# A change to a kernel

A Trainium2 kernel in raw Bass. Each change is traced through the code before it is run; then its result is given, and at the end why.

## The kernel

This version passes the check below. Lines that stand in the diff are not repeated here, as marked.

~~~python
from contextlib import ExitStack
import concourse.bass as bass
from concourse import mybir
F32 = mybir.dt.float32
F32R = mybir.dt.float32r
U32 = mybir.dt.uint32
ALU = mybir.AluOpType
ACT = mybir.ActivationFunctionType
AX_X = mybir.AxisListType.X
P = 128
EULER = 2.718281828459045
EPS_TOPK = 1e-08
EPS_NORM = 1e-08
def build(nc, x, cond, gate_w, gate_b, time_w, time_b, ew1, eb1, ew2, eb2, sw1, sb1, sw2, sb2, mod_w, out):
    B, L, D = x.shape
    E = gate_w.shape[1]
    H = sw1.shape[1]
    R = L // D
    RH = R // 2
    DC = D // P
    IC = D // P
    HC = H // P
    HALF = RH * D
    SLOTS = 2
    SEG = 3
    HEAD = L // 3
    WRIST = 2 * (L // 3)
    NOT_WRIST, NOT_HEAD = 1, 2
    GROUPS = 2 * B
    COEF = SLOTS * SEG + SEG * E
    AGG = 3
    assert HALF == 512 and B == 2 and E == 4 and DC == 2 and R == 4
    STEPS = GROUPS * (1 + SLOTS)
# ... lines 34 to 40 stand in the diff
        ends = [[0, -(-(HEAD - r) // R), -(-(WRIST - r) // R), D] for r in range(half * RH, half * RH + RH)]
        runs = []
        for s in range(SEG):
            spans = [(e[s], e[s + 1]) for e in ends]
            if len(set(spans)) == 1:
                runs.append((s, 0, RH, *spans[0]))
            else:
                runs += [(s, n, 1, *span) for n, span in enumerate(spans)]
        return runs
    with ExitStack() as ctx:
        def sb(name, shape, dt=F32):
            return ctx.enter_context(nc.sbuf_tensor(name, shape, dt))
        def sem(name):
            return ctx.enter_context(nc.semaphore(name))
        x_raw = sb("x_raw", [P, B, 2, IC, HALF])
        acc = sb("acc", [P, DC, GROUPS * HALF])
        x_hi = sb("x_hi", [P, DC, GROUPS * HALF], F32R)
        x_lo = sb("x_lo", [P, DC, GROUPS * HALF], F32R)
        gelu = sb("gelu", [P, G_RING, HALF])
        h_hi = sb("h_hi", [P, H_RING, HALF], F32R)
        h_lo = sb("h_lo", [P, H_RING, HALF], F32R)
        w1_raw = sb("w1_raw", [P, DC, H])
        w2_raw = sb("w2_raw", [P, HC, D])
        w1_hi = sb("w1_hi", [P, 2, DC, HC, P], F32R)
        w1_lo = sb("w1_lo", [P, 2, DC, HC, P], F32R)
        w2_hi = sb("w2_hi", [P, 2, HC, D], F32R)
        w2_lo = sb("w2_lo", [P, 2, HC, D], F32R)
# ... lines 68 to 76 stand in the diff
        time_b_sb = sb("time_b_sb", [B, 2 * E])
        cond_col = sb("cond_col", [P, DC, B])
        silu_t = sb("silu_t", [P, DC, B])
        silu_e = sb("silu_e", [P, DC, B])
        silu = sb("silu", [P, DC, B])
        base_e = sb("base_e", [P, E])
        lg = sb("lg", [B, 3 * E])
        lt = sb("lt", [B, 8, E])
        prob = sb("prob", [B, 8])
        top = sb("top", [B, 8])
        top_i = sb("top_i", [B, 8], U32)
        rt = sb("rt", [B, 8, SLOTS])
        ident2 = sb("ident2", [B, B])
        iota_e = sb("iota_e", [B, E])
        seg_mask = sb("seg_mask", [B, 2, E])
        coef_row = sb("coef_row", [B, COEF])
        coef_diag = sb("coef_diag", [B, B, COEF])
        coef = sb("coef", [P, B, COEF])
        bias_t = sb("bias_t", [P, B, SEG, E])
        bias_s = sb("bias_s", [P, DC, B, SEG])
        bias = sb("bias", [P, DC, B, SEG])
        mod_raw = sb("mod_raw", [P, DC, D])
        mod_y = sb("mod_y", [P, IC, B])
        mod_t = sb("mod_t", [P, B, IC, D])
        mod_hi = sb("mod_hi", [P, B, IC, D], F32R)
        mod_lo = sb("mod_lo", [P, B, IC, D], F32R)
        mod_sq = sb("mod_sq", [P, B, IC, D])
        norm_sq = sb("norm_sq", [P, B * DC])
        minus_half = sb("minus_half", [P, B * DC])
        minus_one = sb("minus_one", [B, 1])
        norm = sb("norm", [P, B * DC])
        rows = sb("rows", [P, IC, HALF])
        rows_hi = sb("rows_hi", [P, IC, HALF], F32R)
        rows_lo = sb("rows_lo", [P, IC, HALF], F32R)
        y = sb("y", [P, DC, HALF])
        ident = sb("ident", [P, P])
        ones = sb("ones", [P, P])
        hid = [ctx.enter_context(nc.psum_tensor(f"hid{n}", [P, HALF], F32)) for n in range(HID_RING)]
        mlp = [ctx.enter_context(nc.psum_tensor(f"mlp{n}", [P, HALF], F32)) for n in range(DC)]
        extra = [ctx.enter_context(nc.psum_tensor(f"extra{n}", [P, HALF], F32)) for n in range(2)]
        x_landed = [sem(f"x_landed{g}") for g in range(GROUPS)]
        w1_landed = sem("w1_landed")
        w2_landed = sem("w2_landed")
        b1_landed = [sem(f"b1_landed{n}") for n in range(LOADS)]
        cond_landed = sem("cond_landed")
        router_landed = sem("router_landed")
        b2_landed = sem("b2_landed")
        mod_landed = sem("mod_landed")
        pool_step = sem("pool_step")
        dve_step = sem("dve_step")
        consts_ready = sem("consts_ready")
        silu_exp_ready = sem("silu_exp_ready")
        silu_ready = sem("silu_ready")
        sw_hi_ready = sem("sw_hi_ready")
# ... lines 131 to 148 stand in the diff
        diag_ready = sem("diag_ready")
        mod_ready = sem("mod_ready")
        norm_sq_ready = sem("norm_sq_ready")
        norm_ready = sem("norm_ready")
        rows_copied = sem("rows_copied")
        rows_ready = sem("rows_ready")
        y_ready = sem("y_ready")
        stored = sem("stored")
        block = ctx.enter_context(nc.Block())
# ... lines 158 to 165 stand in the diff
        def span(g, dc=None):
            return slice(g * HALF, (g + 1) * HALF)
        w1_src = [sw1.rearrange("(c p) h -> p c h", p=P), ew1.rearrange("e (c p) h -> e p c h", p=P)]
        w2_src = [sw2.rearrange("(p j) d -> p j d", j=HC), ew2.rearrange("e (p j) d -> e p j d", j=HC)]
        b1_src = [sb1.rearrange("(p j) -> p j", j=HC), eb1.rearrange("e (p j) -> e p j", j=HC)]
        x_src = x.rearrange("b (c p f r) d -> b f p c (r d)", p=P, f=2, r=RH)
        out_dst = out.rearrange("b (c p f r) d -> b f p c (r d)", p=P, f=2, r=RH)
        @block.sync
        def _(sp):
# ... lines 175 to 191 stand in the diff
            for g in range(GROUPS):
                for oc in range(DC):
                    sp.wait_ge(y_ready, DC * g + oc + 1)
                    sp.dma_start(out_dst[g // 2, g % 2][:, oc], y[:, oc]).then_inc(stored, 16)
            sp.wait_ge(stored, 16 * DC * GROUPS)
        @block.gpsimd
        def _(pool):
            chain = [0]
            def link(ins):
                chain[0] += 1
# ... lines 202 to 224 stand in the diff
            g.memset(seg_mask[:, 0, NOT_HEAD:NOT_HEAD + 1], 0.0)
            g.memset(seg_mask[:, 1, NOT_WRIST:NOT_WRIST + 1], 0.0)
            g.memset(prob[:], -1.0).then_inc(consts_ready, 1)
            pool.wait_ge(consts_ready, 1)
            pool.wait_ge(cond_landed, 16 * B)
            link(g.tensor_scalar(silu_t[:], cond_col[:], -1.0, None, ALU.mult))
# ... lines 231 to 238 stand in the diff
            link(g.tensor_scalar(lt[:, 3], lt[:, 1], 1.0, None, ALU.add))
            link(g.tensor_tensor(lt[:, 4], lt[:, 0], lt[:, 3], ALU.mult))
            link(g.tensor_tensor(lt[:, 4], lt[:, 4], lt[:, 2], ALU.add))
            link(g.tensor_scalar(rt[:, 0, 0:1], lt[:, 4, 0:1], lt[:, 4, 1:2], lt[:, 4, 2:3], ALU.max, ALU.max))
            link(g.tensor_scalar(rt[:, 0, 0:1], rt[:, 0, 0:1], lt[:, 4, 3:4], None, ALU.max))
            link(g.tensor_scalar(lt[:, 5], lt[:, 4], rt[:, 0, 0:1], None, ALU.subtract))
            link(g.tensor_tensor(lt[:, 6], base_e[0:B, :], lt[:, 5], ALU.pow))
            link(g.tensor_tensor(rt[:, 7], lt[:, 6, 0:2], lt[:, 6, 2:4], ALU.add))
            link(g.tensor_tensor(rt[:, 0, 1:2], rt[:, 7, 0:1], rt[:, 7, 1:2], ALU.add))
            link(g.tensor_tensor(rt[:, 0, 0:1], rt[:, 0, 1:2], minus_one[:, 0:1], ALU.pow))
            g.tensor_scalar(prob[:, 0:E], lt[:, 6], rt[:, 0, 0:1], None, ALU.mult).then_inc(prob_ready, 1)
            pool.wait_ge(top_ready, 1)
            link(g.tensor_tensor(rt[:, 1, 0:1], top[:, 0:1], top[:, 1:2], ALU.add))
            link(g.tensor_scalar(rt[:, 1, 0:1], rt[:, 1, 0:1], EPS_TOPK, None, ALU.add))
            link(g.tensor_tensor(rt[:, 1, 1:2], rt[:, 1, 0:1], minus_one[:, 0:1], ALU.pow))
            link(g.tensor_scalar(rt[:, 2], top[:, 0:SLOTS], rt[:, 1, 1:2], None, ALU.mult))
            link(g.tensor_copy(rt[:, 3], top_i[:, 0:SLOTS]))
            link(g.tensor_scalar(rt[:, 4], rt[:, 3], float(NOT_HEAD), -1.0, ALU.is_equal, ALU.mult))
            link(g.tensor_scalar(rt[:, 5], rt[:, 3], float(NOT_WRIST), -1.0, ALU.is_equal, ALU.mult))
            link(g.tensor_scalar(rt[:, 4:6], rt[:, 4:6], 1.0, None, ALU.add))
            by_slot = coef_row[:, 0:SLOTS * SEG].rearrange("b (s g) -> b s g", g=SEG)
            by_expert = coef_row[:, SLOTS * SEG:].rearrange("b (g e) -> b g e", e=E)
            g.tensor_tensor(by_slot[:, :, 0], rt[:, 2], rt[:, 4], ALU.mult)
            g.tensor_tensor(by_slot[:, :, 1], rt[:, 2], rt[:, 5], ALU.mult)
            g.tensor_copy(by_slot[:, :, 2], rt[:, 2])
            for s in range(SLOTS):
                link(g.tensor_scalar(lt[:, s], iota_e[:], rt[:, 3, s:s + 1], rt[:, 2, s:s + 1],
                                     ALU.is_equal, ALU.mult))
            link(g.tensor_tensor(by_expert[:, 2], lt[:, 0], lt[:, 1], ALU.add))
            link(g.tensor_tensor(by_expert[:, 0], by_expert[:, 2], seg_mask[:, 0], ALU.mult))
            link(g.tensor_tensor(by_expert[:, 1], by_expert[:, 2], seg_mask[:, 1], ALU.mult))
            for b in range(B):
                last = g.tensor_scalar(coef_diag[:, b], coef_row[:], ident2[:, b:b + 1], None, ALU.mult)
            last.then_inc(diag_ready, 1)
            for n in range(1, LOADS):
                if n == 2:
# ... lines 275 to 281 stand in the diff
                for c in range(DC):
                    link(g.tensor_copy(w1_hi[:, u, c], src[:, c]))
                    g.tensor_tensor(w1_lo[:, u, c], src[:, c], w1_hi[:, u, c].bitcast(F32), ALU.subtract).then_inc(w1_ready, 1)
                pool.wait_ge(w2_landed, 16 * (n + 1))
                if n in LAST_STEP_OF_BUFFER:
                    pool.wait_ge(h_used, HC * LAST_STEP_OF_BUFFER[n])
                for c in range(2):
                    js = slice(c * HC // 2, (c + 1) * HC // 2)
                    link(g.tensor_copy(w2_hi[:, u, js], w2_raw[:, js]))
# ... lines 291 to 323 stand in the diff
                nc.scalar.activation(w2_hi[:, 0, js], w2_raw[:, js], ACT.Copy).then_inc(sw_hi_ready, 1)
            def extras(names):
                for name in names:
                    if name[0] == "x":
                        copy_x(int(name[1]))
                    elif name[0] == "T":
                        copy_rows(name)
            for t in range(STEPS):
                load = UNITS[t // 2][0]
                for j in range(HC):
                    n = HC * t + j
                    act.wait_ge(hidden_ready, n + 1)
                    if n >= G_RING:
                        act.wait_ge(h_ready, n - G_RING + 1)
                    if j == 0:
                        act.wait_ge(b1_landed[load], 16)
                    nc.scalar.activation(gelu[:, n % G_RING], hid[n % HID_RING][:], ACT.Gelu_apprx_tanh,
                                         bias=b1[:, load, j:j + 1]).then_inc(gelu_ready, 1)
                    extras(hooks(t, j))
            extras(TAIL)
        @block.vector
        def _(dve):
            chain = [0]
            def link(ins):
                chain[0] += 1
# ... lines 349 to 368 stand in the diff
                        if load == 0:
                            last = v.scalar_tensor_tensor(out=to, in0=of, scalar=bias[:, c, b, s:s + 1], in1=to,
                                                          op0=ALU.add, op1=ALU.add)
                        else:
# ... lines 373 to 388 stand in the diff
                        dve.wait_ge(coef_ready, 1)
                        dve.wait_ge(b2_landed, 16 * (1 + E))
                        for c in range(DC):
                            link(v.tensor_tensor(bias_t[:], coef[:, :, SLOTS * SEG:].rearrange("p b (g e) -> p b g e", e=E),
                                                 eb2_col[:, c, :].unsqueeze(1).unsqueeze(1).to_broadcast([P, B, SEG, E]), ALU.mult))
                            link(v.tensor_reduce(bias_s[:, c], bias_t[:], AX_X, ALU.add))
                            v.tensor_scalar(bias[:, c], bias_s[:, c], sb2_col[:, c:c + 1], None, ALU.add).then_inc(bias_ready, 1)
                    elif name == "modT":
                        dve.wait_ge(cond_landed, 16 * B)
                        link(v.tensor_scalar(mod_y[:], cond_col[:], float(D) ** -0.5, None, ALU.mult))
                        for b in range(B):
                            for c in range(IC):
                                v.tensor_scalar(mod_t[:, b, c], extra[0][:, c * D:(c + 1) * D], mod_y[:, c, b:b + 1],
                                                None, ALU.mult).then_inc(mod_scaled, 1)
                        dve.wait_ge(mod_scaled, B * IC)
                        v.tensor_tensor(mod_sq[:], mod_t[:], mod_t[:], ALU.mult).then_inc(mod_ready, 1)
                        v.tensor_copy(mod_hi[:], mod_t[:]).then_inc(mod_ready, 1)
                        dve.wait_ge(mod_ready, 2)
                        v.tensor_tensor(mod_lo[:], mod_t[:], mod_hi[:], ALU.subtract).then_inc(mod_ready, 1)
                    elif name == "normsq":
                        v.tensor_scalar(norm_sq[:], extra[0][:, 0:B * DC], EPS_NORM, None, ALU.add).then_inc(norm_sq_ready, 1)
                    elif name[0] == "T":
                        f = 2 * int(name[1]) + int(name[2])
                        for c in range(IC):
                            dve.wait_ge(rows_copied, IC * f + c + 1)
                            link(v.tensor_copy(rows_hi[:, c], rows[:, c]))
                            v.tensor_tensor(rows_lo[:, c], rows[:, c], rows_hi[:, c], ALU.subtract).then_inc(rows_ready, 1)
                    elif name[0] == "M":
# ... lines 417 to 441 stand in the diff
                    extras(["coef"])
                if t > 0:
                    add_step(t - 1)
                for j in range(HC):
                    n = HC * t + j
                    if n >= H_RING:
                        dve.wait_ge(h_used, n - H_RING + 1)
                    dve.wait_ge(gelu_ready, n + 1)
                    v.tensor_copy(h_hi[:, n % H_RING], gelu[:, n % G_RING]).then_inc(h_hi_ready, 1)
                    dve.wait_ge(h_hi_ready, n + 1)
# ... lines 452 to 457 stand in the diff
                        chain[0] += 1
                        dve.wait_ge(dve_step, chain[0])
                        v.max_index(top_i[:], top[:], prob[:]).then_inc(top_ready, 1)
            add_step(STEPS - 1)
# ... lines 462 to 473 stand in the diff
                if k == 0:
                    return
                was = USES[k - 1]
                if was[0] == "x":
                    pe.wait_ge(x_copied, DC * (int(was[1]) + 1))
                elif was[0] == "T":
                    pe.wait_ge(rows_copied, IC * (2 * int(was[1]) + int(was[2]) + 1))
                elif was[0] == "M":
                    pe.wait_ge(y_ready, DC * (2 * int(was[1]) + int(was[2]) + 1))
# ... lines 483 to 492 stand in the diff
                        pe.wait_ge(x_landed[grp], 16)
                        for c in range(DC):
                            for r in range(RH):
                                for i in range(IC):
# ... lines 497 to 523 stand in the diff
                    elif name == "coef":
                        pe.wait_ge(diag_ready, 1)
                        last = nc.tensor.matmul(extra[0][:, 0:B * COEF], ones[0:B, :],
                                                coef_diag[:].rearrange("b c k -> b (c k)"), start=True, stop=True)
                    elif name == "modT":
                        pe.wait_ge(mod_landed, 16)
                        for i in range(IC):
                            for o in range(DC):
                                k = i * D + o * P
                                last = nc.tensor.transpose(extra[0][:, k:k + P], mod_raw[:, o, i * P:(i + 1) * P], ident[:])
                    elif name == "normsq":
                        pe.wait_ge(mod_ready, 1)
                        for b in range(B):
                            for o in range(DC):
                                k = b * DC + o
                                for i in range(IC):
                                    last = nc.tensor.matmul(extra[0][:, k:k + 1], mod_sq[:, b, i, o * P:(o + 1) * P],
# ... lines 541 to 563 stand in the diff
                grp = 2 * b + t % 2
                u = load % 2
# ... lines 566 to 604 stand in the diff
        'L0_cond_sw2', 'L0_cond_sb2', 'L1_cond_weight']
_OUTS = [((2, 1024, 256), 'float32')]
def kernel(**inputs):
    import numpy as _np
    import concourse.bacc as _bacc
    from concourse import mybir as _mybir
    from concourse.bass_utils import run_bass_kernel_spmd as _run
    nc = _bacc.Bacc("TRN2", target_bir_lowering=False, num_devices=1)
    arrays, args = {}, []
    for name in _INS:
        a = _np.ascontiguousarray(inputs[name])
        arrays[f"in_{name}_dram"] = a
        args.append(nc.dram_tensor(f"in_{name}_dram", a.shape, _mybir.dt.from_np(a.dtype), kind="ExternalInput").ap())
    for i, (shape, dtype) in enumerate(_OUTS):
        dt = _mybir.dt.from_np(_np.dtype(dtype))
        args.append(nc.dram_tensor(f"out_{i}_dram", shape, dt, kind="ExternalOutput").ap())
    build(nc, *args)
    r = _run(nc, [arrays], core_ids=[0])
    return r.results[0]["out_0_dram"]
~~~

## The check

Each version is built for the chip and then run in the instruction-level simulator with its race detector on. The run must end, and the outputs must be finite and agree with the reference within bounds. A version can fail by a data race, a semaphore race, a deadlock, NaN or inf, wrong values, a read of memory that it has not written, or a refusal by the build. The simulator fills memory that was never written with NaN and refuses most reads of bytes that still belong to an earlier tile.

## Change 1, to the kernel above

~~~diff
--- before.py
+++ after.py
@@ -34,7 +34,7 @@
     LOADS = 1 + B * SLOTS
     H_RING, HID_RING, G_RING = 4, 4, 3
     LAG = 3
-    USES = ["x0", "x1", "agg", "logits", "coef", "x2", "x3", "modT", "normsq",
+    USES = ["x0", "x1", "x2", "x3", "logits", "coef", "modT", "normsq",
             "T00", "M00", "T01", "M01", "T10", "M10", "T11", "M11"]
     USE = {name: n for n, name in enumerate(USES)}
     def segments(half):
@@ -68,9 +68,11 @@
         b1 = sb("b1", [P, LOADS, HC])
         eb2_col = sb("eb2_col", [P, DC, E])
         sb2_col = sb("sb2_col", [P, DC])
-        agg_w = sb("agg_w", [P, R, IC, AGG])
-        agg_t = sb("agg_t", [P, R, IC])
-        gate_in = sb("gate_in", [P, AGG, DC, B])
+        RUNS = 3
+        run_sum = sb("run_sum", [P, SEG, DC, B, RUNS])
+        seg_sum = sb("seg_sum", [P, SEG, DC, B])
+        avg_w = sb("avg_w", [P, AGG, DC, E])
+        seg_w = sb("seg_w", [P, SEG, DC, E])
         gate_w_sb = sb("gate_w_sb", [P, AGG, DC, E])
         time_w_sb = sb("time_w_sb", [P, DC, 2 * E])
         gate_b_sb = sb("gate_b_sb", [B, E])
@@ -131,18 +133,24 @@
         w1_ready = sem("w1_ready")
         w2_ready = sem("w2_ready")
         x_copied = sem("x_copied")
-        x_ready = sem("x_ready")
+        x_ready = [sem(f"x_ready{g}") for g in range(GROUPS)]
+        sw1_landed = [sem(f"sw1_landed{c}") for c in range(DC)]
+        ident_ready = sem("ident_ready")
+        seg_w_ready = sem("seg_w_ready")
+        seg_sum_ready = sem("seg_sum_ready")
+        rows_in_psum = sem("rows_in_psum")
+        conv_ready = sem("conv_ready")
         hidden_ready = sem("hidden_ready")
         gelu_ready = sem("gelu_ready")
         h_hi_ready = sem("h_hi_ready")
         h_ready = sem("h_ready")
+        step_ready = sem("step_ready")
         h_used = sem("h_used")
         acc_ready = sem("acc_ready")
         extra_ready = sem("extra_ready")
         coef_ready = sem("coef_ready")
         bias_ready = sem("bias_ready")
         mod_scaled = sem("mod_scaled")
-        gate_in_ready = sem("gate_in_ready")
         logits_ready = sem("logits_ready")
         prob_ready = sem("prob_ready")
         top_ready = sem("top_ready")
@@ -158,8 +166,8 @@
         UNITS = [(0, 0), (0, 1)] + [(1 + b * SLOTS + s, b) for b in range(B) for s in range(SLOTS)]
         LAST_STEP_OF_BUFFER = {2: 4, 3: 6, 4: 8}
         def hooks(t, j):
-            return {(0, 1): ["x1"], (0, 3): ["agg"], (0, 5): ["logits"], (1, 0): ["coef"], (1, 5): ["x2"],
-                    (2, 4): ["x3"], (3, 2): ["modT"], (3, 6): ["normsq"],
+            return {(0, 0): ["x1"], (0, 1): ["x2", "sum0"], (0, 2): ["x3", "sum1"], (0, 3): ["sum2"],
+                    (0, 4): ["sum3"], (0, 5): ["logits"], (1, 0): ["coef"], (3, 2): ["modT"], (3, 6): ["normsq"],
                     (7, 2): ["T00"], (7, 6): ["M00"], (8, 2): ["T01"], (8, 6): ["M01"],
                     (11, 2): ["T10"], (11, 6): ["M10"]}.get((t, j), [])
         TAIL = ["T11", "M11"]
@@ -175,17 +183,29 @@
             def load_x(g):
                 sp.dma_start(x_raw[:, g // 2, g % 2], x_src[g // 2, g % 2]).then_inc(x_landed[g], 16)
             load_x(0)
-            sp.dma_start(w1_raw[:], w1_src[0]).then_inc(w1_landed, 16)
+            for c in range(DC):
+                sp.dma_start(w1_raw[:, c], w1_src[0][:, c]).then_inc(sw1_landed[c], 16)
+            sp.dma_start(b1[:, 0, :], b1_src[0]).then_inc(b1_landed[0], 16)
             sp.dma_start(w2_raw[:], w2_src[0]).then_inc(w2_landed, 16)
             for g in range(1, GROUPS):
                 load_x(g)
+            with nc.allow_non_contiguous_dma(reason="a few hundred numbers, onto partitions"):
+                for b in range(B):
+                    sp.dma_start(cond_col[:, :, b], cond[b].rearrange("(c p) -> p c", p=P)).then_inc(cond_landed, 16)
+                sp.dma_start(gate_w_sb[:], gate_w.rearrange("(a c p) e -> p a c e", a=AGG, p=P)).then_inc(router_landed, 16)
+                sp.dma_start(time_w_sb[:], time_w.rearrange("(c p) e -> p c e", p=P)).then_inc(router_landed, 16)
+                sp.dma_start(gate_b_sb[:], gate_b.rearrange("(a e) -> a e", a=1).to_broadcast([B, E])).then_inc(router_landed, 16)
+                sp.dma_start(time_b_sb[:], time_b.rearrange("(a e) -> a e", a=1).to_broadcast([B, 2 * E])).then_inc(router_landed, 16)
+                sp.dma_start(sb2_col[:], sb2.rearrange("(c p) -> p c", p=P)).then_inc(b2_landed, 16)
+                for e in range(E):
+                    sp.dma_start(eb2_col[:, :, e], eb2[e].rearrange("(c p) -> p c", p=P)).then_inc(b2_landed, 16)
             sp.dma_start(mod_raw[:], mod_w[0, :, :, 0].rearrange("(c p) i -> p c i", p=P)).then_inc(mod_landed, 16)
             sp.wait_ge(top_ready, 1)
             for n in range(1, LOADS):
                 b, s = (n - 1) // SLOTS, (n - 1) % SLOTS
                 e = sp.value_load(top_i[b:b + 1, s:s + 1], min_val=0, max_val=E - 1)
                 sp.dma_start(b1[:, n, :], b1_src[1][bass.ds(e, 1)].rearrange("e p j -> p (e j)")).then_inc(b1_landed[n], 16)
-                sp.wait_ge(w1_ready, 2 * n)
+                sp.wait_ge(w1_ready, 2 * DC + 2 * (n - 1))
                 sp.dma_start(w1_raw[:], w1_src[1][bass.ds(e, 1)].rearrange("e p c h -> p (e c) h")).then_inc(w1_landed, 16)
                 sp.wait_ge(w2_ready, 2 * n)
                 sp.dma_start(w2_raw[:], w2_src[1][bass.ds(e, 1)].rearrange("e p j d -> p (e j) d")).then_inc(w2_landed, 16)
@@ -202,23 +222,15 @@
                 ins.then_inc(pool_step, 1)
                 pool.wait_ge(pool_step, chain[0])
             g = nc.gpsimd
+            link(g.memset(ident[:], 0.0))
+            g.affine_select(out=ident[:], in_=ident[:], compare_op=ALU.not_equal, fill=1.0, base=0,
+                            pattern=[[-1, P]], channel_multiplier=1).then_inc(ident_ready, 1)
+            pool.wait_ge(ident_ready, 1)
             g.memset(ones[:], 1.0)
-            link(g.memset(ident[:], 0.0))
-            link(g.affine_select(out=ident[:], in_=ident[:], compare_op=ALU.not_equal, fill=1.0, base=0,
-                                 pattern=[[-1, P]], channel_multiplier=1))
             g.tensor_copy(ident2[:], ident[0:B, 0:B])
             g.memset(base_e[:], EULER)
             g.memset(minus_half[:], -0.5)
             g.memset(minus_one[:], -1.0)
-            token = dict(pattern=[[1, R], [P * R, IC]], channel_multiplier=R)
-            link(g.memset(agg_w[:, :, :, 0], 1.0 / L))
-            link(g.memset(agg_w[:, :, :, 1], 1.0 / (L - (WRIST - HEAD))))
-            link(g.affine_select(out=agg_t[:], in_=agg_w[:, :, :, 1], compare_op=ALU.is_ge, fill=0.0,
-                                 base=-WRIST, **token))
-            link(g.affine_select(out=agg_w[:, :, :, 2], in_=agg_w[:, :, :, 1], compare_op=ALU.is_ge, fill=0.0,
-                                 base=-HEAD, **token))
-            link(g.tensor_tensor(agg_w[:, :, :, 1], agg_w[:, :, :, 1], agg_w[:, :, :, 2], ALU.subtract))
-            link(g.tensor_tensor(agg_w[:, :, :, 1], agg_w[:, :, :, 1], agg_t[:], ALU.add))
             for e in range(E):
                 g.memset(iota_e[:, e:e + 1], float(e))
             link(g.memset(seg_mask[:], 1.0))
@@ -231,8 +243,19 @@
             flat = "p c b -> p (c b)"
             g.tensor_tensor(silu_e[:].rearrange(flat), base_e[:, 0:DC * B], silu_t[:].rearrange(flat),
                             ALU.pow).then_inc(silu_exp_ready, 1)
+            pool.wait_ge(router_landed, 64)
+            for a, tokens in enumerate((L, L - (WRIST - HEAD), L - HEAD)):
+                last = g.tensor_scalar(avg_w[:, a], gate_w_sb[:, a], 1.0 / tokens, None, ALU.mult)
+            link(last)
+            link(g.tensor_tensor(seg_w[:, 0], avg_w[:, 0], avg_w[:, 1], ALU.add))
+            g.tensor_tensor(seg_w[:, 1], avg_w[:, 0], avg_w[:, 2], ALU.add)
+            g.tensor_tensor(seg_w[:, 2], seg_w[:, 0], avg_w[:, 2], ALU.add).then_inc(seg_w_ready, 1)
+            for grp in range(1, GROUPS):
+                pool.wait_ge(x_copied, DC * (grp + 1))
+                for c in range(DC):
+                    g.tensor_tensor(x_lo[:, c, span(grp)], acc[:, c, span(grp)], x_hi[:, c, span(grp)],
+                                    ALU.subtract).then_inc(x_ready[grp], 1)
             pool.wait_ge(logits_ready, 1)
-            pool.wait_ge(router_landed, 64)
             link(g.tensor_tensor(lt[:, 0], lg[:, 0:E], gate_b_sb[:], ALU.add))
             link(g.tensor_tensor(lt[:, 1:3], lg[:, E:3 * E].rearrange("b (a e) -> b a e", a=2),
                                  time_b_sb[:].rearrange("b (a e) -> b a e", a=2), ALU.add))
@@ -275,7 +298,7 @@
                     pool.wait_ge(norm_sq_ready, 1)
                     g.tensor_tensor(norm[:], norm_sq[:], minus_half[:], ALU.pow).then_inc(norm_ready, 1)
                 u = n % 2
-                pool.wait_ge(w1_landed, 16 * (n + 1))
+                pool.wait_ge(w1_landed, 16 * n)
                 if n in LAST_STEP_OF_BUFFER:
                     pool.wait_ge(hidden_ready, HC * LAST_STEP_OF_BUFFER[n])
                 src = w1_raw[:].rearrange("p c (m j) -> p c j m", j=HC)
@@ -291,33 +314,23 @@
                     g.tensor_tensor(w2_lo[:, u, js], w2_raw[:, js], w2_hi[:, u, js].bitcast(F32), ALU.subtract).then_inc(w2_ready, 1)
         @block.scalar
         def _(act):
-            with nc.allow_non_contiguous_dma(reason="a few hundred numbers, onto partitions"):
-                for b in range(B):
-                    act.dma_start(cond_col[:, :, b], cond[b].rearrange("(c p) -> p c", p=P)).then_inc(cond_landed, 16)
-                act.dma_start(b1[:, 0, :], b1_src[0]).then_inc(b1_landed[0], 16)
-                act.dma_start(gate_w_sb[:], gate_w.rearrange("(a c p) e -> p a c e", a=AGG, p=P)).then_inc(router_landed, 16)
-                act.dma_start(time_w_sb[:], time_w.rearrange("(c p) e -> p c e", p=P)).then_inc(router_landed, 16)
-                act.dma_start(gate_b_sb[:], gate_b.rearrange("(a e) -> a e", a=1).to_broadcast([B, E])).then_inc(router_landed, 16)
-                act.dma_start(time_b_sb[:], time_b.rearrange("(a e) -> a e", a=1).to_broadcast([B, 2 * E])).then_inc(router_landed, 16)
-                act.dma_start(sb2_col[:], sb2.rearrange("(c p) -> p c", p=P)).then_inc(b2_landed, 16)
-                for e in range(E):
-                    act.dma_start(eb2_col[:, :, e], eb2[e].rearrange("(c p) -> p c", p=P)).then_inc(b2_landed, 16)
             w1_src_j = w1_raw[:].rearrange("p c (m j) -> p c j m", j=HC)
-            act.wait_ge(w1_landed, 16)
+            def copy_x(grp):
+                act.wait_ge(extra_ready, USE[f"x{grp}"] + 1)
+                for c in range(DC):
+                    nc.scalar.activation(x_hi[:, c, span(grp)], extra[c][:], ACT.Copy)
+                    nc.scalar.activation(acc[:, c, span(grp)], extra[c][:], ACT.Copy).then_inc(x_copied, 1)
+            def copy_rows(name):
+                f = 2 * int(name[1]) + int(name[2])
+                for c in range(IC):
+                    act.wait_ge(rows_in_psum, IC * f + c + 1)
+                    nc.scalar.activation(rows[:, c], extra[c][:], ACT.Copy).then_inc(rows_copied, 1)
+            copy_x(0)
             for q in range(2):
                 js = slice(q * HC // 2, (q + 1) * HC // 2)
                 for c in range(DC):
-                    last = nc.scalar.activation(w1_hi[:, 0, c, js], w1_src_j[:, c, js], ACT.Copy)
-                last.then_inc(sw_hi_ready, 1)
-            def copy_x(grp):
-                act.wait_ge(extra_ready, USE[f"x{grp}"] + 1)
-                for c in range(DC):
-                    nc.scalar.activation(acc[:, c, span(grp)], extra[c][:], ACT.Copy).then_inc(x_copied, 1)
-            def copy_rows(name):
-                act.wait_ge(extra_ready, USE[name] + 1)
-                for c in range(IC):
-                    nc.scalar.activation(rows[:, c], extra[c][:], ACT.Copy).then_inc(rows_copied, 1)
-            copy_x(0)
+                    act.wait_ge(sw1_landed[c], 16)
+                    nc.scalar.activation(w1_hi[:, 0, c, js], w1_src_j[:, c, js], ACT.Copy).then_inc(sw_hi_ready, 1)
             act.wait_ge(w2_landed, 16)
             for q in range(2):
                 js = slice(q * HC // 2, (q + 1) * HC // 2)
@@ -349,20 +362,27 @@
                 ins.then_inc(dve_step, 1)
                 dve.wait_ge(dve_step, chain[0])
             v = nc.vector
-            def split_x(grp):
-                for c in range(DC):
-                    dve.wait_ge(x_copied, DC * grp + c + 1)
-                    link(v.tensor_copy(x_hi[:, c, span(grp)], acc[:, c, span(grp)]))
-                    v.tensor_tensor(x_lo[:, c, span(grp)], acc[:, c, span(grp)], x_hi[:, c, span(grp)],
-                                    ALU.subtract).then_inc(x_ready, 1)
+            def sum_tokens(grp):
+                b, half = grp // 2, grp % 2
+                dve.wait_ge(x_copied, DC * (grp + 1))
+                for n, (s, r, rs, i0, i1) in enumerate(segments(half)):
+                    run = sum(q[0] == s for q in segments(half)[:n]) + half * sum(q[0] == s for q in segments(0))
+                    tokens = acc[:, :, span(grp)].rearrange("p c (r i) -> p c r i", r=RH)[:, :, r:r + rs, i0:i1]
+                    last = v.tensor_reduce(run_sum[:, s, :, b, run], tokens, mybir.AxisListType.XY, ALU.add)
+                if grp == GROUPS - 1:
+                    link(last)
+                    v.tensor_reduce(seg_sum[:], run_sum[:], AX_X, ALU.add).then_inc(seg_sum_ready, 1)
             def add_step(t):
                 load, b = UNITS[t // 2]
                 half = t % 2
-                dve.wait_ge(h_used, HC * (t + 1))
                 if t == 0:
                     dve.wait_ge(bias_ready, DC)
                 g0 = (2 * b + half) * HALF
                 for c in range(DC):
+                    if c < DC - 1:
+                        dve.wait_ge(step_ready, t + 1)
+                    else:
+                        dve.wait_ge(h_used, HC * (t + 1))
                     for s, r, rs, i0, i1 in segments(half):
                         to = acc[:, c, g0:g0 + HALF].rearrange("p (r i) -> p r i", r=RH)[:, r:r + rs, i0:i1]
                         of = mlp[c][:].rearrange("p (r i) -> p r i", r=RH)[:, r:r + rs, i0:i1]
@@ -373,16 +393,17 @@
                             k = (load - 1) % SLOTS * SEG + s
                             last = v.scalar_tensor_tensor(out=to, in0=of, scalar=coef[:, b, k:k + 1], in1=to,
                                                           op0=ALU.mult, op1=ALU.add)
-                last.then_inc(acc_ready, 1)
+                    last.then_inc(acc_ready, 1)
             def extras(names):
                 for name in names:
                     if name[0] == "x":
-                        split_x(int(name[1]))
                         continue
-                    dve.wait_ge(extra_ready, USE[name] + 1)
-                    if name == "agg":
-                        v.tensor_copy(gate_in[:], extra[0][:, 0:DC * B * AGG].rearrange("p (c b a) -> p a c b", c=DC, b=B)).then_inc(gate_in_ready, 1)
-                    elif name == "logits":
+                    if name[:3] == "sum":
+                        sum_tokens(int(name[3]))
+                        continue
+                    if name in ("logits", "coef", "modT", "normsq"):
+                        dve.wait_ge(extra_ready, USE[name] + 1)
+                    if name == "logits":
                         v.tensor_copy(lg[:], extra[0][0:B, 0:3 * E]).then_inc(logits_ready, 1)
                     elif name == "coef":
                         v.tensor_copy(coef[:].rearrange("p b k -> p (b k)"), extra[0][:, 0:B * COEF]).then_inc(coef_ready, 1)
@@ -417,25 +438,26 @@
                         b, f = int(name[1]), 2 * int(name[1]) + int(name[2])
                         dve.wait_ge(norm_ready, 1)
                         for c in range(DC):
+                            dve.wait_ge(conv_ready, DC * f + c + 1)
                             if f > 0:
                                 dve.wait_ge(stored, 16 * DC * f)
                             v.scalar_tensor_tensor(out=y[:, c], in0=extra[c][:], scalar=norm[:, b * DC + c:b * DC + c + 1],
                                                    in1=rows[:, c], op0=ALU.mult, op1=ALU.add).then_inc(y_ready, 1)
-            dve.wait_ge(silu_exp_ready, 1)
-            link(v.tensor_scalar(silu_t[:], silu_e[:], 1.0, None, ALU.add))
-            link(v.reciprocal(silu_e[:], silu_t[:]))
-            v.tensor_tensor(silu[:], silu_e[:], cond_col[:], ALU.mult).then_inc(silu_ready, 1)
+            link(v.memset(run_sum[:], 0.0))
+            for c in range(DC):
+                dve.wait_ge(x_copied, c + 1)
+                v.tensor_tensor(x_lo[:, c, span(0)], acc[:, c, span(0)], x_hi[:, c, span(0)],
+                                ALU.subtract).then_inc(x_ready[0], 1)
             w1_src_j = w1_raw[:].rearrange("p c (m j) -> p c j m", j=HC)
             for q in range(2):
                 js = slice(q * HC // 2, (q + 1) * HC // 2)
-                dve.wait_ge(sw_hi_ready, q + 1)
                 for c in range(DC):
-                    last = v.tensor_tensor(w1_lo[:, 0, c, js], w1_src_j[:, c, js], w1_hi[:, 0, c, js], ALU.subtract)
-                last.then_inc(w1_ready, 1)
-            split_x(0)
+                    dve.wait_ge(sw_hi_ready, DC * q + c + 1)
+                    v.tensor_tensor(w1_lo[:, 0, c, js], w1_src_j[:, c, js], w1_hi[:, 0, c, js],
+                                    ALU.subtract).then_inc(w1_ready, 1)
             for q in range(2):
                 js = slice(q * HC // 2, (q + 1) * HC // 2)
-                dve.wait_ge(sw_hi_ready, 2 + q + 1)
+                dve.wait_ge(sw_hi_ready, 2 * DC + q + 1)
                 v.tensor_tensor(w2_lo[:, 0, js], w2_raw[:, js], w2_hi[:, 0, js], ALU.subtract).then_inc(w2_ready, 1)
             for t in range(STEPS):
                 if t == 1:
@@ -452,6 +474,11 @@
                     v.tensor_tensor(h_lo[:, n % H_RING], gelu[:, n % G_RING], h_hi[:, n % H_RING],
                                     ALU.subtract).then_inc(h_ready, 1)
                     extras([name for name in hooks(t, j) if name != "coef"])
+                    if (t, j) == (0, 3):
+                        dve.wait_ge(silu_exp_ready, 1)
+                        link(v.tensor_scalar(silu_t[:], silu_e[:], 1.0, None, ALU.add))
+                        link(v.reciprocal(silu_e[:], silu_t[:]))
+                        v.tensor_tensor(silu[:], silu_e[:], cond_col[:], ALU.mult).then_inc(silu_ready, 1)
                     if (t, j) == (0, HC - 1):
                         dve.wait_ge(prob_ready, 1)
                         v.max(top[:], prob[:]).then_inc(dve_step, 1)
@@ -462,12 +489,12 @@
             extras(TAIL)
         @block.tensor
         def _(pe):
-            def product(to, pairs):
+            def product(to, pairs, first=True, final=True):
                 last = len(pairs) - 1
                 for k, ((s_hi, s_lo), (m_hi, m_lo)) in enumerate(pairs):
-                    nc.tensor.matmul(to, s_hi, m_hi, start=(k == 0), stop=False)
+                    nc.tensor.matmul(to, s_hi, m_hi, start=(first and k == 0), stop=False)
                     nc.tensor.matmul(to, s_hi, m_lo, start=False, stop=False)
-                    ins = nc.tensor.matmul(to, s_lo, m_hi, start=False, stop=(k == last))
+                    ins = nc.tensor.matmul(to, s_lo, m_hi, start=False, stop=(final and k == last))
                 return ins
             def free_extra(name):
                 k = USE[name]
@@ -483,10 +510,12 @@
                 elif was == "modT":
                     pe.wait_ge(mod_scaled, B * IC)
                 else:
-                    pe.wait_ge({"agg": gate_in_ready, "logits": logits_ready, "coef": coef_ready,
+                    pe.wait_ge({"logits": logits_ready, "coef": coef_ready,
                                 "normsq": norm_sq_ready}[was], 1)
             def extras(names):
                 for name in names:
+                    if name[:3] == "sum":
+                        continue
                     free_extra(name)
                     if name[0] == "x":
                         grp = int(name[1])
@@ -497,27 +526,14 @@
                                     k = (r * IC + i) * P
                                     last = nc.tensor.transpose(extra[c][:, k:k + P],
                                                                x_raw[:, grp // 2, grp % 2, i, r * D + c * P:r * D + (c + 1) * P], ident[:])
-                    elif name == "agg":
-                        for grp in range(GROUPS):
-                            pe.wait_ge(x_landed[grp], 16)
-                        for c in range(DC):
-                            for b in range(B):
-                                k = (c * B + b) * AGG
-                                n = 0
-                                for r in range(R):
-                                    for i in range(IC):
-                                        n += 1
-                                        last = nc.tensor.matmul(extra[0][:, k:k + AGG],
-                                                                x_raw[:, b, r // RH, i, r % RH * D + c * P:r % RH * D + (c + 1) * P],
-                                                                agg_w[:, r, i], start=(n == 1), stop=(n == R * IC))
                     elif name == "logits":
-                        pe.wait_ge(gate_in_ready, 1)
-                        pe.wait_ge(router_landed, 64)
+                        pe.wait_ge(seg_sum_ready, 1)
+                        pe.wait_ge(seg_w_ready, 1)
                         pe.wait_ge(silu_ready, 1)
-                        for a in range(AGG):
+                        for a in range(SEG):
                             for c in range(DC):
-                                nc.tensor.matmul(extra[0][0:B, 0:E], gate_in[:, a, c], gate_w_sb[:, a, c],
-                                                 start=(a + c == 0), stop=(a == AGG - 1 and c == DC - 1))
+                                nc.tensor.matmul(extra[0][0:B, 0:E], seg_sum[:, a, c], seg_w[:, a, c],
+                                                 start=(a + c == 0), stop=(a == SEG - 1 and c == DC - 1))
                         for c in range(DC):
                             last = nc.tensor.matmul(extra[0][0:B, E:3 * E], silu[:, c], time_w_sb[:, c],
                                                     start=(c == 0), stop=(c == DC - 1))
@@ -541,23 +557,31 @@
                                                             ones[:, 0:1], start=(i == 0), stop=(i == IC - 1))
                     elif name[0] == "T":
                         b, f = int(name[1]), int(name[2])
-                        pe.wait_ge(acc_ready, 2 * (SLOTS * b + SLOTS + B - 1) + f + 1)
-                        for i in range(IC):
-                            for r in range(RH):
-                                for c in range(DC):
+                        t = 2 * (SLOTS * b + SLOTS + B - 1) + f
+                        for c in range(DC):
+                            pe.wait_ge(acc_ready, DC * t + c + 1)
+                            for i in range(IC):
+                                for r in range(RH):
                                     k = (2 * b + f) * HALF + r * D + i * P
                                     last = nc.tensor.transpose(extra[i][:, r * D + c * P:r * D + (c + 1) * P],
                                                                acc[:, c, k:k + P], ident[:])
+                                if c == DC - 1:
+                                    last.then_inc(rows_in_psum, 1)
+                        continue
                     elif name[0] == "M":
                         b, f = int(name[1]), int(name[2])
-                        pe.wait_ge(rows_ready, IC * (2 * b + f + 1))
                         pe.wait_ge(mod_ready, 3)
-                        for o in range(DC):
-                            os = slice(o * P, (o + 1) * P)
-                            last = product(extra[o][:], [((mod_hi[:, b, i, os], mod_lo[:, b, i, os]), (rows_hi[:, i], rows_lo[:, i]))
-                                                         for i in range(IC)])
+                        for i in range(IC):
+                            pe.wait_ge(rows_ready, IC * (2 * b + f) + i + 1)
+                            for o in range(DC):
+                                os = slice(o * P, (o + 1) * P)
+                                last = product(extra[o][:], [((mod_hi[:, b, i, os], mod_lo[:, b, i, os]), (rows_hi[:, i], rows_lo[:, i]))],
+                                               first=(i == 0), final=(i == IC - 1))
+                                if i == IC - 1:
+                                    last.then_inc(conv_ready, 1)
+                        continue
                     last.then_inc(extra_ready, 1)
-            pe.wait_ge(consts_ready, 1)
+            pe.wait_ge(ident_ready, 1)
             extras(["x0"])
             for t in range(STEPS):
                 load, b = UNITS[t // 2]
@@ -566,39 +590,44 @@
                 def first(j):
                     n = HC * t + j
                     if j == 0:
-                        pe.wait_ge(x_ready, DC * (grp + 1))
-                    if load == 0 and j in (0, HC // 2):
-                        pe.wait_ge(w1_ready, 1 + j // (HC // 2))
-                    elif load and j == 0:
-                        pe.wait_ge(w1_ready, 2 * (load + 1))
+                        pe.wait_ge(x_ready[grp], DC)
+                    if load and j == 0:
+                        pe.wait_ge(w1_ready, 2 * DC + 2 * load)
                     if n >= HID_RING:
                         pe.wait_ge(gelu_ready, n - HID_RING + 1)
-                    product(hid[n % HID_RING][:], [((w1_hi[:, u, c, j], w1_lo[:, u, c, j]),
-                                                    (x_hi[:, c, span(grp)], x_lo[:, c, span(grp)]))
-                                                   for c in range(DC)]).then_inc(hidden_ready, 1)
-                def second(j):
+                    for c in range(DC):
+                        if t == 0 and j % (HC // 2) == 0:
+                            pe.wait_ge(w1_ready, j // (HC // 2) * DC + c + 1)
+                        last = product(hid[n % HID_RING][:], [((w1_hi[:, u, c, j], w1_lo[:, u, c, j]),
+                                                               (x_hi[:, c, span(grp)], x_lo[:, c, span(grp)]))],
+                                       first=(c == 0), final=(c == DC - 1))
+                    last.then_inc(hidden_ready, 1)
+                def second(j, c):
                     n = HC * t + j
-                    if load == 0 and j in (0, HC // 2):
+                    if t == 0 and j % (HC // 2) == 0:
                         pe.wait_ge(w2_ready, 1 + j // (HC // 2))
                     elif load and j == 0:
                         pe.wait_ge(w2_ready, 2 * (load + 1))
                     if j == 0 and t > 0:
-                        pe.wait_ge(acc_ready, t)
+                        pe.wait_ge(acc_ready, DC * (t - 1) + c + 1)
                     pe.wait_ge(h_ready, n + 1)
-                    q = n % HID_RING
-                    for c in range(DC):
-                        cs = slice(c * P, (c + 1) * P)
-                        nc.tensor.matmul(mlp[c][:], w2_hi[:, u, j, cs], h_hi[:, q], start=(j == 0), stop=False)
-                        nc.tensor.matmul(mlp[c][:], w2_hi[:, u, j, cs], h_lo[:, q], start=False, stop=False)
-                        last = nc.tensor.matmul(mlp[c][:], w2_lo[:, u, j, cs], h_hi[:, q], start=False, stop=(j == HC - 1))
-                    last.then_inc(h_used, 1)
+                    q = n % H_RING
+                    cs = slice(c * P, (c + 1) * P)
+                    last = product(mlp[c][:], [((w2_hi[:, u, j, cs], w2_lo[:, u, j, cs]), (h_hi[:, q], h_lo[:, q]))],
+                                   first=(j == 0), final=(j == HC - 1))
+                    if c == DC - 1:
+                        last.then_inc(h_used, 1)
+                    elif j == HC - 1:
+                        last.then_inc(step_ready, 1)
                 for j in range(HC):
                     first(j)
                     extras(hooks(t, j))
                     if j >= LAG:
-                        second(j - LAG)
-                for j in range(HC - LAG, HC):
-                    second(j)
+                        for c in range(DC):
+                            second(j - LAG, c)
+                for c in range(DC):
+                    for j in range(HC - LAG, HC):
+                        second(j, c)
             extras(TAIL)
 _INS = ['x', 'cond_1024', 'L0_cond_gate_w', 'L0_cond_gate_b', 'L0_cond_time_w', 'L0_cond_time_b',
         'L0_cond_ew1', 'L0_cond_eb1', 'L0_cond_ew2', 'L0_cond_eb2', 'L0_cond_sw1', 'L0_cond_sb1',
~~~

### Trace

1. The hunks, in order.
   - USES drops "agg" and puts x2 and x3 early; hooks follow.
   - run_sum, seg_sum, avg_w and seg_w replace agg_w, agg_t and gate_in.
   - x_ready becomes one semaphore per group; sw1_landed per chunk, ident_ready, seg_w_ready, seg_sum_ready, rows_in_psum, conv_ready and step_ready are new.
   - SP takes over ACT's small loads. Shared w1 arrives in two chunks.
   - Pool builds seg_w and x_lo of groups 1 to 3.
   - ACT writes x_hi itself.
   - DVE sums tokens, makes silu later, and signals acc_ready per c.
   - PE splits products, the last three `second` calls, and T and M per chunk.

2. extra_ready counts. T and M now `continue` past `last.then_inc(extra_ready, 1)`. Increments are x0..x3 = 1..4, logits 5, coef 6, modT 7, normsq 8, equal to USE+1. DVE waits only for those four names and ACT for x. T goes by rows_in_psum, M by conv_ready. Counts agree.

3. Is ident or ones read too early? PE now waits `ident_ready`, incremented by the affine_select that finishes ident. ident2's copy follows `pool.wait_ge(ident_ready, 1)`. ones is first read by PE for coef, after diag_ready, which Pool raises after `pool.wait_ge(consts_ready, 1)` and many linked instructions. Closed.

4. w1 for the shared unit. ACT waits `sw1_landed[c]`, and sw_hi_ready counts 1..4 over (q,c); DVE waits DC*q+c+1 and raises w1_ready to 4. PE at t=0 waits 1, 2 at j=0 and 3, 4 at j=4 (H is not printed; HC=8 fits the hooks up to (3,6) and the constants). w2 uses sw_hi_ready 5, 6 = 2*DC+q+1. SP's load n=1 waits w1_ready 4, Pool then makes 5, 6; n=2 waits 6; PE load 1 waits 6. Pool's `16 * n` matches w1_landed, which now counts expert loads only. Pool increments only after a load that waited for the earlier total, so two sources never mix.

5. x path. ACT writes x_hi, then acc, and x_copied rides on the acc copy, the last read of `extra[c]`. Activations are strict FIFO, so x_copied also covers x_hi. PE for x1 waits x_copied 2, x2 waits 4, x3 waits 6, logits 8, so no transpose overwrites a bank still being read. x_lo of group 0 waits x_copied c+1; Pool waits 4, 6, 8. PE waits `x_ready[grp], DC`: two increments each, one engine per semaphore.
   Can add_step change acc while Pool reads it? add_step(1) writes group 1 after step_ready 2, which PE raises after passing x_ready[1]. Group 2 is t=2 and group 3 is t=3, likewise. Ordered.

6. Is Pool's subtraction legal? `x_hi[:, c, span(grp)]` is F32R without `.bitcast(F32)`, whereas Pool's w1_lo and w2_lo lines carry the bitcast. DVE mixes F32 and F32R freely, Pool already writes F32R, and all operands are 4-byte SBUF. The Trainium skill does not say Pool refuses a mixed pair. It reads the same bytes, so this stays only a residual builder risk.

7. Segment sums. HEAD=341, WRIST=682. Ends for r=0..3: 86, 85, 85, 85 and 171, 171, 170, 170. Half 0 gives two runs for s=0, two for s=1, one for s=2; half 1 gives one each. Run indices: s=0: 0, 1, then 2; s=1 the same; s=2: 0, then 1. RUNS=3 suffices, and s=2 run 2 holds zero from the linked memset. Input [P,DC,rs,w] reduces over XY to [P,DC], matching `run_sum[:, s, :, b, run]`. Final reduction is [P,3,2,2,3] to [P,3,2,2], contiguous, four free dimensions.
   acc position i of row r is token 4i+r, agreeing with the ends. The final reduction is behind `link(last)`; all four groups have been summed by sum3. These reads precede add_step(0) on DVE itself.

8. Weights. Old columns: 1/1024 over all; 1/683 outside [341,682); 1/683 from 341 on. New token counts are 1024, 683, 683. Segment 0 gets a0+a1, segment 1 a0+a2, segment 2 a0+a1+a2. Same mathematics. avg_w and seg_w[:,0] are linked before they are read. router_landed 64 covers four DMAs, and the later gate_b and time_b reads remain after it.

9. Deadlock at t=0? PE: first(0), x1; first(1), x2 needs x_copied 4, given by ACT after gelu 0; first(2), x3 needs 6, after gelu 1; first(3), second(0); first(4), second(1); first(5), then logits. Logits needs silu_ready (DVE j=3, where Pool's silu_exp depends on no DVE work) and seg_sum_ready (DVE j=4, x_copied 8 after gelu 2). DVE n=4 needs h_used 1, from second(0). gelu 3 needs h_ready 1. Pool's x_copied waits lie before logits_ready, and x_copied is raised only by ACT. No cycle.

10. Split second. The tail runs c=0 for j=5,6,7, raising step_ready, then c=1 raising h_used. DVE c=0 reads mlp[0] while PE writes mlp[1], separate tensors of a full 2 KiB bank each. PE matmuls complete in order, so step_ready covers all of mlp[0]. At the next step, second(0,c) waits acc_ready DC*(t-1)+c+1: t=1 gives 1, 2; t=11 gives 21, 22. h slots are released only by c=1; n=9 overwrites n=5's slot after h_used 6. `q = n % H_RING` equals the old index, both rings being 4.

11. T and M. T00 uses t=6, acc_ready 13, 14, produced at DVE's t=7 start, before hook (7,2). T11 uses t=11, acc_ready 23, 24, before TAIL. rows_in_psum rises for i once c=1 has finished that bank, and ACT reads extra[0] while PE writes extra[1]. M waits rows_copied through free_extra and rows_ready per i; extra[0] and extra[1] each open with first at i=0 and close at i=1. Groups are open together but in different banks, so one `start` does not clear the other. The Trainium skill's PSUM page restricts that clear to the output's own bank. conv_ready per o orders DVE's read. The next T waits y_ready, protecting rows, rows_hi and the banks.

12. DVE's silu moved: chain counts go through link, and the later `v.max` adds its own. silu_t is rewritten after silu_exp_ready, raised by Pool's last reader. b1's contiguous rows are like the expert loads outside the permission block.

13. Weighing. Every wait checked has its count, and no race or cycle was found. The riskiest new access is Pool's x_lo reading acc and x_hi, closed by `pool.wait_ge(x_copied, DC * (grp + 1))`; its missing bitcast is the main doubt. A pass is forecast.

Verdict before the run: it passes the check (chance of passing: 76 in 100).

### Result

The version passed the check.

## Why change 1 passed

A near version failed with a data race:

~~~text
RaceCondition: Single-core race (core 0)
WRITE(run_sum) without proper synchronization with prior op WRITE(run_sum) which is Pool instruction #13, but this WRITE is only synchronized with Pool instructions through #7.
Prior Instruction I-191 :  PL Memset out=[dt.float32@run_sum_set:[[36, 128], [1, 36]]] mode=Const constant=0 
Current Instruction I-719 : DVE TensorReduce wait:S[x_copied]>=2 out=[dt.float32@run_sum_set:[[36, 128], [6, 2]]] in=[dt.float32@acc_set:[[4096, 128], [2048, 2], [256, 1], [1, 86]]] op=AluOpType.add axis=AxisListType.XY 
~~~

From that version to this one:

~~~diff
--- before.py
+++ after.py
@@ -232,5 +232,4 @@
             g.memset(minus_half[:], -0.5)
             g.memset(minus_one[:], -1.0)
-            g.memset(run_sum[:], 0.0)
             for e in range(E):
                 g.memset(iota_e[:, e:e + 1], float(e))
@@ -445,4 +444,5 @@
                             v.scalar_tensor_tensor(out=y[:, c], in0=extra[c][:], scalar=norm[:, b * DC + c:b * DC + c + 1],
                                                    in1=rows[:, c], op0=ALU.mult, op1=ALU.add).then_inc(y_ready, 1)
+            link(v.memset(run_sum[:], 0.0))
             for c in range(DC):
                 dve.wait_ge(x_copied, c + 1)
~~~

`run_sum` is a new buffer. `sum_tokens` writes only some of its runs, and the final `v.tensor_reduce(seg_sum[:], run_sum[:], AX_X, ALU.add)` reads all three. For s=2 only runs 0 and 1 are written, so run 2 must be zeroed first, and the zeroing must finish before any partial sum lands. The passing version does this on the engine that writes the sums: `link(v.memset(run_sum[:], 0.0))` increments dve_step and waits for it before DVE goes on.

In the near version the same memset stood on Pool, as `g.memset(run_sum[:], 0.0)`. The message names that Pool Memset and the first DVE TensorReduce, 86 tokens per row with `S[x_copied]>=2`: the first run of sum0. By the message, that wait orders DVE only behind Pool instructions through #7 (likely the identity build, through `ident_ready`, PE's transposes and ACT's copies), while the memset is #13. A late memset could wipe finished sums.

The deciding rule, from the message, is that two writes to the same bytes of one buffer from different engines need an ordering chain that covers the earlier write. On one engine, the Trainium skill's Vector page reports stale reads between consecutive DVE ops with no semaphore; `link` supplies that semaphore here. The near version on a chip: not run.

The trace in hindsight. Step 7 decided the point that mattered: it recounted the run indices (s=0 and s=1 use 0, 1 and 2; s=2 uses 0 and 1) and tied the unwritten run to "zero from the linked memset". It treated this as a matter of the value and said little of the order between the memset and the sums, which is where the near version broke. Step 13 placed the riskiest access at Pool's x_lo instead. The result settles the doubt of step 6 for this build and simulator: the F32R operand without a bitcast was accepted. It also settles step 12's load of b1 outside the permission block. Step 4 rested on HC=8, inferred because H is not printed.

To carry over. When a change adds a buffer that is zeroed once and then partly filled, check that the zeroing is ordered before the first fill; if another engine zeroes it, follow the filler's waits back and see that they reach the memset itself.
